# A change to a kernel

A Trainium2 kernel in Tile for eight cores. Each change is traced through the code before it is run; then its result is given, and at the end why.

## The inputs

From the reference program:

~~~python
kernel_name = 'mk_metaformer_d1_conv_nchw128_r4_de9199'
_drawn_inputs = setup_float32
def setup_float32(seed: int=0):
    np.random.seed(seed)
    _w = jnp.asarray
    def _rec_inputs():
        import jax
        import jax.numpy as jnp
        _gk = jax.random.key(0)
        x = -7.109e-05 + 0.9999 * jax.random.normal(jax.random.fold_in(_gk, 1), (8, 32, 64, 64), jnp.float32)
        return x
    x = _rec_inputs()
    def _L0_conv_setup():
        import jax, jax.numpy as jnp
        import numpy as np
        HEADS = 4
        DIM_HEAD = 32
        LN_EPS = 1e-05
        key = jax.random.key(0)
        k1, k2, k3 = jax.random.split(key, 3)
        B, C, T, F = (8, 32, 64, 64)
        hidden = HEADS * DIM_HEAD
        x = jax.random.normal(k1, (B, C, T, F), dtype=jnp.float32)
        w_qkv = jax.random.normal(k2, (hidden * 3, C), dtype=jnp.float32) * (1.0 / np.sqrt(C))
        b_qkv = jnp.zeros((hidden * 3,), dtype=jnp.float32)
        w_out = jax.random.normal(k3, (C, hidden), dtype=jnp.float32) * (1.0 / np.sqrt(hidden))
        b_out = jnp.zeros((C,), dtype=jnp.float32)
        g_ln = jnp.ones((C,), dtype=jnp.float32)
        return {'x': x, 'w_qkv': w_qkv, 'b_qkv': b_qkv, 'w_out': w_out, 'b_out': b_out, 'g_ln': g_ln}
    _L0_conv_all = _L0_conv_setup()
    _L0_conv_in = {k: v for k, v in _L0_conv_all.items() if k in ('w_qkv', 'b_qkv', 'w_out', 'b_out', 'g_ln')}
    del _L0_conv_all
    def _L0_ffn_setup():
        import jax, jax.numpy as jnp
        import numpy as np
        B, N, D, C, E, K = (8, 2048, 32, 32, 8, 2)
        key = jax.random.key(0)
        k0, k1, k2 = jax.random.split(key, 3)
        x = jax.random.normal(k0, (B, N, D), dtype=jnp.float32)
        router_w = jax.random.normal(k1, (D, E), dtype=jnp.float32) * 0.05
        router_b = jnp.zeros((E,), dtype=jnp.float32)
        expert_w = jax.random.normal(k2, (E, D, C), dtype=jnp.float32) * (1.0 / np.sqrt(D))
        expert_b = jnp.zeros((E, C), dtype=jnp.float32)
        return {'x': x, 'router_w': router_w, 'router_b': router_b, 'expert_w': expert_w, 'expert_b': expert_b}
    _L0_ffn_all = _L0_ffn_setup()
    _L0_ffn_in = {k: v for k, v in _L0_ffn_all.items() if k in ('router_w', 'router_b', 'expert_w', 'expert_b')}
    del _L0_ffn_all
    return {'x': x, 'L0_conv_w_qkv': _L0_conv_in['w_qkv'], 'L0_conv_b_qkv': _L0_conv_in['b_qkv'], 'L0_conv_w_out': _L0_conv_in['w_out'], 'L0_conv_b_out': _L0_conv_in['b_out'], 'L0_conv_g_ln': _L0_conv_in['g_ln'], 'L0_ffn_router_w': _L0_ffn_in['router_w'], 'L0_ffn_router_b': _L0_ffn_in['router_b'], 'L0_ffn_expert_w': _L0_ffn_in['expert_w'], 'L0_ffn_expert_b': _L0_ffn_in['expert_b']}
def setup_float32(seed=0):
    import zlib
    import numpy as np
    out = dict(_drawn_inputs(seed))
    spreads = {'L0_conv_b_qkv': (0.0, 2.0),
     'L0_conv_b_out': (0.0, 0.1),
     'L0_conv_g_ln': (1.0, 0.2),
     'L0_ffn_router_b': (0.0, 0.1),
     'L0_ffn_expert_b': (0.0, 0.1)}
    factors = {'L0_conv_w_qkv': 8.0, 'L0_conv_w_out': 8.0}
    for name, (base, spread) in spreads.items():
        noise = np.random.default_rng([zlib.crc32(name.encode()), seed]).standard_normal(out[name].shape)
        drawn = base * np.exp(spread * noise) if base else spread * noise
        out[name] = jnp.asarray(drawn.astype(out[name].dtype))
    for name, factor in factors.items():
        out[name] = (out[name] * factor).astype(out[name].dtype)
    return out
def setup_inputs():
    return {k: jnp.asarray(v).astype(jnp.bfloat16) for k, v in setup_float32(0).items()}
~~~

## The kernel

This version passes the check below.

~~~python
import numpy as np
import ml_dtypes
import concourse.bass as bass
from concourse import mybir
from concourse.libnrt import logical_to_physical_core_id, PhysicalAddress
from concourse.replica_groups import get_dma_mask_from_physical
F32 = mybir.dt.float32
F32R = mybir.dt.float32r
BF = mybir.dt.bfloat16
I32 = mybir.dt.int32
ACT = mybir.ActivationFunctionType
ALU = mybir.AluOpType
AX = mybir.AxisListType
ENG = mybir.EngineType
LN_EXP_SET = 6
NORM2_LIMIT = 160.0
def input_shard_spec():
    return {"x": (("core_a", "core_b", "hbm"), None, None, None)}
def kernel(tc, ins, outs):
    nc = tc.nc
    x_d = ins["x"]
    wqkv, bqkv = ins["L0_conv_w_qkv"], ins["L0_conv_b_qkv"]
    wout, bout, gln = ins["L0_conv_w_out"], ins["L0_conv_b_out"], ins["L0_conv_g_ln"]
    rw, rb = ins["L0_ffn_router_w"], ins["L0_ffn_router_b"]
    ew, eb = ins["L0_ffn_expert_w"], ins["L0_ffn_expert_b"]
    out = outs[0]
    p = np.arange(128)
    eye = np.eye(128)
    bdg = (p[:, None] // 32 == p[None, :] // 32).astype(np.float64)
    cen = eye - bdg / 32.0
    gm = (p[:, None] // 32 == np.arange(4)[None, :]).astype(np.float64)
    z = np.zeros((128, 44))
    for i in range(44):
        if i % 16 >= 12:
            z[:, i] = gm[:, i % 16 - 12]
    last = (p % 32 == 31).astype(np.float64)[:, None]
    sel = np.zeros((128, 4, 128))
    for t in range(4):
        for g in range(4):
            sel[32 * g + 4 * t + p // 32, t, p] = 1.0
    coef = np.ones((128, 2, 33))
    coef[:, 0, 32], coef[:, 1, 32] = 6.0 / 38.4, 0.0
    perm = ((p[:, None] % 32) * 4 + p[:, None] // 32 == p[None, :]).astype(np.float64)
    egm = (p[:, None] // 8 == np.arange(16)[None, :]).astype(np.float64)
    consts = np.concatenate([cen, bdg / 32.0, eye, gm, z, last, coef.reshape(128, 66), egm, perm], axis=1)
    NCB = consts.shape[1]
    cb_d = nc.inline_tensor(consts.astype(ml_dtypes.bfloat16), name="cst_b")
    se_d = nc.inline_tensor(sel.reshape(128, 512).astype(ml_dtypes.bfloat16), name="cst_e")
    with tc.sbuf_pool(name="per", bufs=1) as P, tc.sbuf_pool(name="wk", bufs=3) as W, \
            tc.psum_pool(name="pa", bufs=1) as PA0, tc.psum_pool(name="pb", bufs=3) as PB, \
            tc.psum_pool(name="pc", bufs=1) as PC:
        turn = []
        def PA(shape):
            turn.append(0)
            return PA0.tile(shape, F32, name="a%d" % (len(turn) % 2))
        nc.scalar.add_instruction(mybir.InstLoadActFuncSet(
            name=nc.get_next_instruction_name(), act_func_set_id=LN_EXP_SET, ins=[], outs=[]))
        wz = P.tile([128, 512], BF, name="wz")
        nc.vector.memset(wz[:], 0.0)
        xv = x_d[:, :, :, :].rearrange("b c (g t) f -> (b g) c (t f)", g=4)
        x = P.tile([128, 1024], BF, name="x")
        cb = P.tile([128, NCB], BF, name="cb")
        nc.sync.dma_start(out=x[:, 0:512], in_=xv[:, :, 0:512])
        nc.scalar.dma_start(out=cb[:], in_=cb_d[:, :])
        wb3 = P.tile([128, 3, 33], BF, name="wb3")
        nc.sync.dma_start(out=x[:, 512:1024], in_=xv[:, :, 512:1024])
        nc.scalar.dma_start(out=wb3[:, :, 0:32], in_=wqkv[:, :].rearrange("(s p) c -> p s c", s=3))
        nc.sync.dma_start(out=wb3[:, :, 32:33], in_=bqkv[:].rearrange("(s p) -> p s", s=3).unsqueeze(2))
        won = P.tile([32, 128], BF, name="won")
        nc.sync.dma_start(out=won[:], in_=wout[:, :])
        sel = P.tile([128, 4, 128], BF, name="sel")
        nc.sync.dma_start(out=sel[:].rearrange("p a b -> p (a b)"), in_=se_d[:, :])
        cenb, bdgb, ident = (cb[:, 128 * i:128 * i + 128] for i in range(3))
        gmb, zb, lastb = cb[:, 384:388], cb[:, 388:432], cb[:, 432:433]
        coef = cb[:, 433:499].rearrange("p (s c) -> p s c", s=2)
        egmb, permb = cb[:, 499:515], cb[:, 515:643]
        bog = P.tile([128, 2], BF, name="bog")
        nc.sync.dma_start(out=bog[:, 0:1], in_=bout[:].unsqueeze(0).unsqueeze(2).to_broadcast([4, 32, 1]))
        nc.sync.dma_start(out=bog[:, 1:2], in_=gln[:].unsqueeze(0).unsqueeze(2).to_broadcast([4, 32, 1]))
        rwr = P.tile([128, 8], BF, name="rwr")
        nc.sync.dma_start(out=rwr[:], in_=rw[:, :].unsqueeze(0).to_broadcast([4, 32, 8]))
        rbt = P.tile([128, 8], BF, name="rbt")
        nc.sync.dma_start(out=rbt[:], in_=rb[:].unsqueeze(0).to_broadcast([128, 8]))
        ebr = P.tile([128, 32], BF, name="ebr")
        nc.sync.dma_start(out=ebr[:], in_=eb[:, :].unsqueeze(0).to_broadcast([16, 8, 32]))
        ewr = P.tile([128, 8, 32], BF, name="ewr")
        for g in range(4):
            nc.gpsimd.dma_start(out=ewr[32 * g:32 * g + 32, :, :], in_=ew[:, :, :].rearrange("e d c -> d e c"))
        eps1 = P.tile([128, 1], F32, name="eps1")
        nc.vector.memset(eps1[:], 1e-6)
        eps2 = P.tile([128, 1], F32, name="eps2")
        nc.vector.memset(eps2[:], 1e-5)
        onec = P.tile([128, 1], BF, name="onec")
        nc.vector.memset(onec[:], 1.0)
        xt = P.tile([128, 32, 32], BF, name="xt")
        nc.gpsimd.memset(xt[:, :, 31:32], 1.0)
        order = tc.manual_schedule(engines={ENG.PE, ENG.Activation, ENG.DVE, ENG.Pool})
        order.__enter__()
        def warm(wd, n):
            for _ in range(n):
                nc.tensor.matmul(wd, wz[:, 0:128], wz[:, 0:wd.shape[-1]], start=True, stop=True)
        wd0 = PC.tile([128, 512], F32, name="pt")
        warm(wd0[:], 5)
        xl = P.tile([128, 1024], BF, name="xl")
        wT = P.tile([128, 2, 128], BF, name="wT")
        wr = P.tile([128, 2, 4, 32], BF, name="wr")
        halves = [slice(0, 512), slice(512, 1024)]
        parts = [slice(0, 256), slice(256, 512), slice(512, 1024)]
        sq = P.tile([128, 1024], BF, name="sq")
        xcs = [PB.tile([128, 512], F32, name="b") for _ in range(3)]
        vas = [PA([128, 512]) for _ in range(2)]
        lns = [P.tile([128, q.stop - q.start], F32, name="ln1%d" % q.start) for q in parts]
        rss = [P.tile([128, q.stop - q.start], F32, name="rs1%d" % q.start) for q in parts]
        def ln_1(i):
            nc.scalar.activation(lns[i][:], vas[i][:, 0:parts[i].stop - parts[i].start], ACT.Ln, bias=eps1[:, 0:1])
        def exp_1(i):
            nc.scalar.activation(rss[i][:], lns[i][:], ACT.Exp, scale=-0.5)
        def mul_1(i):
            nc.vector.tensor_tensor(xl[:, parts[i]], xcs[i][:, 0:parts[i].stop - parts[i].start], rss[i][:], ALU.mult)
        for i in range(2):
            nc.tensor.matmul(xcs[i][:, 0:256], cenb, x[:, parts[i]], start=True, stop=True)
            nc.scalar.activation(sq[:, parts[i]], xcs[i][:, 0:256], ACT.Square)
        nc.tensor.matmul(xcs[2][:], cenb, x[:, parts[2]], start=True, stop=True)
        for i in range(2):
            nc.tensor.matmul(vas[i][:, 0:256], bdgb, sq[:, parts[i]], start=True, stop=True)
        ln_1(0)
        ln_1(1)
        exp_1(0)
        exp_1(1)
        nc.vector.tensor_copy(wr[:], wb3[:, 0:2, 0:32].unsqueeze(2).to_broadcast([128, 2, 4, 32]))
        wsq = P.tile([128, 2, 33], BF, name="wsq")
        wsf = P.tile([128, 2, 33], F32, name="wsf")
        wn2 = P.tile([128, 2], F32, name="wn2")
        bad = P.tile([128, 2], BF, name="bad")
        flag = P.tile([1, 1], I32, name="flag")
        nc.gpsimd.tensor_tensor(wsq[:], wb3[:, 0:2, :], coef, ALU.mult)
        nc.gpsimd.tensor_tensor(wsf[:], wsq[:], wb3[:, 0:2, :], ALU.mult)
        tp = PC.tile([128, 288], F32, name="pt")
        for i in range(2):
            nc.tensor.matmul(tp[:, 128 * i:128 * i + 128], wr[:, i].rearrange("p g c -> p (g c)"), ident, start=True, stop=True)
        xcb = P.tile([128, 512], BF, name="xcb")
        nc.vector.tensor_copy(xcb[:], xcs[2][:])
        nc.vector.tensor_tensor(sq[:, parts[2]], xcb[:], xcb[:], ALU.mult)
        vas.append(PA([128, 512]))
        nc.tensor.matmul(tp[:, 256:288], won[:], cenb[0:32, 0:32], start=True, stop=True)
        nc.tensor.matmul(vas[2][:], bdgb, sq[:, parts[2]], start=True, stop=True)
        ln_1(2)
        exp_1(2)
        mul_1(0)
        nc.vector.tensor_copy(wT[:].rearrange("p a b -> p (a b)"), tp[:, 0:256])
        mul_1(1)
        wom = P.tile([128, 4, 32], BF, name="wom")
        nc.vector.scalar_tensor_tensor(wom[:], tp[:, 256:288].unsqueeze(1).to_broadcast([128, 4, 32]), 32.0 ** -0.5 / 4096.0,
                                       gmb.unsqueeze(2).to_broadcast([128, 4, 32]), ALU.mult, ALU.mult)
        nc.vector.reduce_sum(wn2[:], wsf[:], AX.X)
        bqf = P.tile([128, 1], F32, name="bqf")
        nc.vector.tensor_copy(bqf[:], wb3[:, 0, 32:33])
        nc.vector.tensor_scalar(bad[:], wn2[:], NORM2_LIMIT, None, ALU.is_ge)
        wqT, wkT = wT[:, 0, :], wT[:, 1, :]
        bocg = P.tile([128, 1], F32, name="bocg")
        boc = bocg[:, 0:1]
        glf = P.tile([128, 1], F32, name="glf")
        wvr = P.tile([128, 4, 32], BF, name="wvr")
        gx = P.tile([128, 4, 33], BF, name="gx")
        nc.gpsimd.tensor_copy(gx[:, :, 32:33], lastb.unsqueeze(1).to_broadcast([128, 4, 1]))
        nc.gpsimd.tensor_tensor(wvr[:, :, 0:31], wb3[:, 2, 0:31].unsqueeze(1).to_broadcast([128, 4, 31]),
                                wb3[:, 2, 31:32].unsqueeze(1).to_broadcast([128, 4, 31]), ALU.subtract)
        nc.gpsimd.tensor_copy(wvr[:, :, 31:32], wb3[:, 2, 32:33].unsqueeze(1).to_broadcast([128, 4, 1]))
        nc.gpsimd.tensor_copy(glf[:], bog[:, 1:2])
        rww = P.tile([128, 288], BF, name="rww")
        nc.gpsimd.tensor_tensor(rww[:, 0:32].rearrange("p (g e) -> p g e", g=4), rwr[:].unsqueeze(1).to_broadcast([128, 4, 8]),
                                gmb.unsqueeze(2).to_broadcast([128, 4, 8]), ALU.mult)
        nc.gpsimd.tensor_copy(rww[:, 32:288].rearrange("p (o e) -> p o e", e=8), ewr[:].rearrange("p e o -> p o e"))
        cgr = P.tile([128, 128], F32R, name="cgr")
        nc.gpsimd.tensor_scalar(cgr[:], cenb, glf[:, 0:1], None, ALU.mult)
        gmn = P.tile([128, 4], BF, name="gmn")
        nc.gpsimd.tensor_scalar(gmn[:], gmb, 1.0 / 32.0, None, ALU.mult)
        dgr = P.tile([128, 128], F32R, name="dgr")
        nc.gpsimd.tensor_scalar(dgr[:], permb, glf[:, 0:1], None, ALU.mult)
        ebd = P.tile([128, 4, 32, 4], BF, name="ebd")
        for t in range(4):
            nc.gpsimd.tensor_tensor(ebd[:, t], ebr[:].unsqueeze(2).to_broadcast([128, 32, 4]),
                                    egmb[:, 4 * t:4 * t + 4].unsqueeze(1).to_broadcast([128, 32, 4]), ALU.mult)
        cwx = P.tile([128, 288], BF, name="cwx")
        cwl = P.tile([128, 32], BF, name="cwl")
        cwt = P.tile([128, 288], F32R, name="cwt")
        qe = P.tile([128, 4, 1024], BF, name="qe")
        qn = P.tile([128, 4, 1024], BF, name="qn")
        pts = P.tile([128, 128], BF, name="pts")
        rk = P.tile([128, 1], F32, name="rk")
        mo = P.tile([128, 32], BF, name="mo")
        def grp(g):
            return slice(32 * g, 32 * g + 32)
        def q_mm(h, g2):
            qc = PA([128, 2, 512])
            for i in range(2):
                g = 2 * g2 + i
                nc.tensor.matmul(qc[:, i, :], wqT[grp(g), :], xl[grp(g), halves[h]], start=True, stop=True)
            return qc
        def q_act(h, g2, qc):
            nc.scalar.activation(qe[:, 2 * g2:2 * g2 + 2, halves[h]], qc[:], ACT.Exp, bias=bqf[:, 0:1])
        def q_exp(h, g2):
            q_act(h, g2, q_mm(h, g2))
        def q_sums(h):
            sp = PB.tile([128, 128], F32, name="b")
            for t in range(4):
                for g in range(4):
                    nc.tensor.matmul(sp[grp(g), :], zb[:, 12 - 4 * t:44 - 4 * t],
                                     qe[:, g, 512 * h + 128 * t:512 * h + 128 * t + 128], start=t == 0, stop=t == 3)
            return sp
        def q_ln(sp):
            lq = W.tile([128, 128], F32, name="lq")
            nc.scalar.activation(lq[:], sp[:], ACT.Ln)
            return lq
        def q_recip(lq):
            rq = W.tile([128, 128], BF, name="rq")
            nc.scalar.activation(rq[:], lq[:], ACT.Exp, scale=-1.0)
            return rq
        def q_spread(rq, *gs):
            rp = [PB.tile([128, 512], F32, name="b") for _ in gs]
            for t in range(4):
                for i, g in enumerate(gs):
                    nc.tensor.matmul(rp[i][:, 128 * t:128 * t + 128], sel[grp(g), t, :], rq[grp(g), :], start=True, stop=True)
            return rp
        def q_norm(h, g, rp):
            nc.vector.tensor_tensor(qn[:, g, halves[h]], rp[:], qe[:, g, halves[h]], ALU.mult)
        def k_mm(hh, g2):
            kp = PA([128, 2, 4, 128])
            for t in range(4):
                b = 128 * (4 * hh + t)
                for i in range(2):
                    g = 2 * g2 + i
                    nc.tensor.matmul(kp[:, i, t, :], xl[grp(g), b:b + 128], wkT[grp(g), :], start=True, stop=True)
            return kp
        def k_act(kp):
            ke = W.tile([128, 2, 4, 128], BF, name="ke")
            nc.scalar.activation(ke[:], kp[:], ACT.Exp)
            return ke
        def k_sums(pt, hh, g2, ke):
            for t in range(4):
                for i in range(2):
                    j = (2 * t + i) % 4
                    end = hh == 1 and g2 == 1 and t >= 2
                    nc.tensor.matmul(pt[grp(j), 0:128], xt[:, 16 * hh + 4 * t + 2 * g2 + i, :], ke[:, i, t, :], start=False, stop=end)
        def bound_pe():
            bdp = PB.tile([1, 1], F32, name="b")
            nc.tensor.matmul(bdp[:], onec[:], bad[:, 0:1], start=True, stop=False)
            nc.tensor.matmul(bdp[:], onec[:], bad[:, 1:2], start=False, stop=True)
            nc.vector.tensor_scalar(flag[:], bdp[:], 0.0, None, ALU.is_gt)
        def shifted_attention():
            wbd = P.tile([128, 2, 4, 128], BF, name="wbd")
            for i in range(2):
                nc.vector.tensor_tensor(wbd[:, i], wT[:, i].unsqueeze(1).to_broadcast([128, 4, 128]),
                                        gmb.unsqueeze(2).to_broadcast([128, 4, 128]), ALU.mult)
            wqb, wkb = (wbd[:, i].rearrange("p g m -> p (g m)") for i in range(2))
            ones = P.tile([128, 128], BF, name="ones")
            nc.vector.memset(ones[:], 1.0)
            mk8 = P.tile([128, 8], F32, name="mk8")
            for g in range(4):
                for h in range(2):
                    kc = PB.tile([128, 512], F32, name="b")
                    nc.tensor.matmul(kc[:], wbd[:, 1, g, :], xl[:, halves[h]], start=True, stop=True)
                    nc.vector.reduce_max(mk8[:, 2 * g + h:2 * g + h + 1], kc[:], AX.X)
            mk = P.tile([128, 1], BF, name="mk")
            nc.vector.reduce_max(mk[:], mk8[:], AX.X)
            mkp = PB.tile([1, 128], F32, name="b")
            nc.tensor.matmul(mkp[:], mk[:], ident, start=True, stop=True)
            nmk = P.tile([128, 128], BF, name="nmk")
            nc.vector.memset(nmk[:], 0.0)
            nc.vector.tensor_scalar(nmk[0:1, :], mkp[:], -1.0, None, ALU.mult)
            bqp = PB.tile([1, 128], BF, name="b")
            nc.tensor.transpose(bqp[:], wb3[:, 0, 32:33], ident)
            bqr = P.tile([128, 128], BF, name="bqr")
            nc.vector.memset(bqr[:], 0.0)
            nc.vector.tensor_copy(bqr[0:1, :], bqp[:])
            mq = P.tile([128, 8, 16], BF, name="mq")
            nmq = P.tile([128, 1024], BF, name="nmq")
            nc.vector.memset(nmq[:], 0.0)
            for t in range(8):
                qp = PB.tile([128, 512], F32, name="b")
                nc.tensor.matmul(qp[:], ones[:], bqr[:].unsqueeze(1).to_broadcast([128, 4, 128]), start=True, stop=False)
                nc.tensor.matmul(qp[:], xl[:, 128 * t:128 * t + 128], wqb, start=False, stop=True)
                nc.vector.reduce_max(mq[:, t, :], qp[:].rearrange("p (a d) -> p a d", d=32), AX.X)
            for h in range(2):
                mqp = PB.tile([16, 512], BF, name="b")
                for t in range(4):
                    nc.tensor.transpose(mqp[:, 128 * t:128 * t + 128], mq[:, 4 * h + t, :], ident)
                nc.vector.tensor_scalar(nmq[0:16, halves[h]], mqp[:], -1.0, None, ALU.mult)
            for h in range(2):
                for g in range(4):
                    qc = PB.tile([128, 512], F32, name="b")
                    nc.tensor.matmul(qc[:], sel[:, g, :], nmq[:, halves[h]], start=True, stop=False)
                    nc.tensor.matmul(qc[:], wbd[:, 0, g, :], xl[:, halves[h]], start=False, stop=True)
                    nc.scalar.activation(qe[:, g, halves[h]], qc[:], ACT.Exp, bias=bqf[:, 0:1])
            rf = P.tile([128, 512], F32, name="rf")
            rq = P.tile([128, 512], BF, name="rq5")
            for h in range(2):
                sp = PB.tile([128, 512], F32, name="b")
                for g in range(4):
                    nc.tensor.matmul(sp[grp(g), :], zb[:, 12:44], qe[:, g, halves[h]], start=True, stop=True)
                nc.vector.tensor_scalar(rf[:], sp[:], 0.5, None, ALU.max)
                nc.scalar.activation(rf[:], rf[:], ACT.Ln)
                nc.scalar.activation(rq[:], rf[:], ACT.Exp, scale=-1.0)
                for g in range(4):
                    rp = PB.tile([128, 512], F32, name="b")
                    nc.tensor.matmul(rp[:], sel[grp(g), 0, :], rq[grp(g), :], start=True, stop=True)
                    nc.vector.tensor_tensor(qn[:, g, halves[h]], rp[:], qe[:, g, halves[h]], ALU.mult)
            pp = PC.tile([128, 512], F32, name="pt")
            for t in range(8):
                kp = PB.tile([128, 512], F32, name="b")
                nc.tensor.matmul(kp[:], ones[:], nmk[:].unsqueeze(1).to_broadcast([128, 4, 128]), start=True, stop=False)
                nc.tensor.matmul(kp[:], xl[:, 128 * t:128 * t + 128], wkb, start=False, stop=True)
                ke = W.tile([128, 512], BF, name="kes")
                nc.scalar.activation(ke[:], kp[:], ACT.Exp)
                nc.tensor.matmul(pp[:], xt[:, 4 * t:4 * t + 4, :].rearrange("p g c -> p (g c)"), ke[:], start=t == 0, stop=t == 7)
            for j in range(4):
                nc.vector.tensor_copy(pts[grp(j), :], pp[grp(j), 128 * j:128 * j + 128])
        def m_chain(n=0):
            mp = PB.tile([128, 512], F32, name="b")
            warm(mp[:, 256:512], n)
            for h in range(4):
                nc.tensor.matmul(mp[grp(h), 0:33], pts[:, grp(h)], gx[:, h, :], start=True, stop=True)
            nc.vector.reciprocal(rk[:], mp[:, 32:33])
            nc.vector.tensor_scalar(mo[:], mp[:, 0:32], rk[:, 0:1], None, ALU.mult)
        def attention():
            pt = PC.tile([128, 512], F32, name="pt")
            def idle(n):
                for _ in range(n):
                    nc.tensor.matmul(pt[:, 256:512], wz[:, 0:128], wz[:, 0:256], start=False, stop=False)
            nc.tensor.matmul(pt[:], wz[:, 0:128], wz[:], start=True, stop=False)
            kp = k_mm(0, 0)
            ke00 = k_act(kp)
            idle(1)
            ra, rb = q_spread(rq0, 0, 1)
            q_norm(0, 0, ra)
            q_norm(0, 1, rb)
            idle(3)
            sp = q_sums(1)
            lq1 = q_ln(sp)
            kp = k_mm(0, 1)
            ke01 = k_act(kp)
            (rc,) = q_spread(rq0, 2)
            q_norm(0, 2, rc)
            idle(1)
            kp = k_mm(1, 0)
            rq1 = q_recip(lq1)
            ke10 = k_act(kp)
            (rd,) = q_spread(rq0, 3)
            q_norm(0, 3, rd)
            k_sums(pt, 0, 0, ke00)
            kp = k_mm(1, 1)
            ke11 = k_act(kp)
            ra, rb = q_spread(rq1, 0, 1)
            q_norm(1, 0, ra)
            q_norm(1, 1, rb)
            k_sums(pt, 0, 1, ke01)
            (rc,) = q_spread(rq1, 2)
            idle(1)
            q_norm(1, 2, rc)
            k_sums(pt, 1, 0, ke10)
            idle(2)
            (rd,) = q_spread(rq1, 3)
            k_sums(pt, 1, 1, ke11)
            nc.vector.tensor_copy(pts[:], pt[:, 0:128])
            q_norm(1, 3, rd)
            m_chain(4)
        wd = PA([128, 512])
        warm(wd[:, 0:256], 9)
        q_exp(0, 0)
        wd = PB.tile([128, 256], F32, name="b")
        warm(wd[:], 2)
        mul_1(2)
        gxp = PB.tile([128, 128], F32, name="b")
        nc.tensor.matmul(gxp[:], wvr[:].rearrange("p j c -> p (j c)"), wom[:].rearrange("p h c -> p (h c)"), start=True, stop=True)
        q_exp(0, 1)
        bound_pe()
        xtp = PC.tile([128, 32, 32], BF, name="pt")
        for t in range(8):
            nc.tensor.transpose(xtp[:, 4 * t:4 * t + 4, :].rearrange("p g c -> p (g c)"), xl[:, 128 * t:128 * t + 128], ident)
        nc.vector.tensor_copy(gx[:, :, 0:32], gxp[:].rearrange("p (h c) -> p h c", h=4))
        q_exp(1, 0)
        need = nc.values_load(flag[0:1, 0:1], engines=(ENG.PE, ENG.Activation, ENG.DVE), min_val=0, max_val=1)
        nc.vector.tensor_copy(xt[:, :, 0:31], xtp[:, :, 0:31])
        cwp = PB.tile([128, 512], F32, name="b")
        warm(cwp[:, 0:256], 2)
        nc.tensor.matmul(cwp[:, 0:288], cenb, rww[:], start=True, stop=True)
        nc.tensor.matmul(cwp[:, 288:289], cenb, bog[:, 0:1], start=True, stop=True)
        nc.vector.tensor_copy(cwx[:], cwp[:, 0:288])
        nc.vector.tensor_tensor(cwl[:], cwp[:, 0:32], cwx[:, 0:32], ALU.subtract)
        nc.vector.tensor_scalar(cwt[:], cwp[:, 0:288], glf[:, 0:1], None, ALU.mult)
        nc.vector.tensor_copy(bocg[:, 0:1], cwp[:, 288:289])
        qc = q_mm(1, 1)
        sp = q_sums(0)
        lq0 = q_ln(sp)
        rq0 = q_recip(lq0)
        q_act(1, 1, qc)
        with tc.If(need, preferred_fallthrough_block=False) as cmp:
            shifted_attention()
            m_chain()
        with cmp.Else():
            attention()
        tmp = P.tile([128, 1024], F32R, name="tmp")
        gT = P.tile([128, 2, 128], BF, name="gT")
        ys = P.tile([128, 8, 1024], BF, name="ys")
        zt = P.tile([128, 8, 1024], BF, name="zt")
        G = [128, 4, 4, 8]
        class Half:
            def __init__(self, h):
                self.h, self.s = h, halves[h]
            def proj(self):
                self.op = PB.tile([128, 512], F32, name="b")
                for g in range(4):
                    nc.tensor.matmul(self.op[grp(g), :], mo[:], qn[:, g, self.s], start=True, stop=True)
            def square2(self):
                self.sq2 = W.tile([128, 512], BF, name="sq2")
                nc.scalar.activation(self.sq2[:], self.op[:], ACT.Square, bias=boc)
            def var2(self):
                self.va = PA([128, 512])
                nc.tensor.matmul(self.va[:], bdgb, self.sq2[:], start=True, stop=True)
            def ln2(self):
                self.ln = W.tile([128, 512], F32, name="ln512")
                nc.scalar.activation(self.ln[:], self.va[:], ACT.Ln, bias=eps2[:, 0:1])
            def exp2(self):
                self.rs = W.tile([128, 512], F32, name="rs512")
                nc.scalar.activation(self.rs[:], self.ln[:], ACT.Exp, scale=-0.5)
            def norm2(self):
                nc.vector.scalar_tensor_tensor(tmp[:, self.s], self.op[:], boc, self.rs[:], ALU.add, ALU.mult)
            def center(self):
                self.tc = PB.tile([128, 512], F32, name="b")
                nc.tensor.matmul(self.tc[:], cenb, x[:, self.s], start=True, stop=False)
            def center_tmp(self):
                nc.tensor.matmul(self.tc[:], cgr[:], tmp[:, self.s], start=False, stop=True)
            def square3(self):
                self.sq3 = W.tile([128, 512], BF, name="sq3")
                nc.scalar.activation(self.sq3[:], self.tc[:], ACT.Square)
            def logits_x(self):
                self.lv = PB.tile([128, 4, 36], F32, name="b") if self.h else wd[:, 0:144].rearrange("p (t c) -> p t c", t=4)
                for t in range(4):
                    c = slice(512 * self.h + 128 * t, 512 * self.h + 128 * t + 128)
                    nc.tensor.matmul(self.lv[:, t, 0:32], x[:, c], cwx[:, 0:32], start=t == 0, stop=False)
                    nc.tensor.matmul(self.lv[:, t, 0:32], x[:, c], cwl[:], start=False, stop=False)
            def logits(self):
                for t in range(4):
                    c = slice(512 * self.h + 128 * t, 512 * self.h + 128 * t + 128)
                    nc.tensor.matmul(self.lv[:, t, 0:32], tmp[:, c], cwt[:, 0:32], start=False, stop=t == 3)
            def var3(self):
                for t in range(4):
                    nc.tensor.matmul(self.lv[:, t, 32:36], self.sq3[:, 128 * t:128 * t + 128], gmn[:], start=True, stop=True)
            def dev3(self):
                l3 = W.tile([128, 4, 4], F32, name="l3")
                nc.scalar.activation(l3[:], self.lv[:, :, 32:36], ACT.Ln, bias=eps2[:, 0:1])
                self.r3 = W.tile([128, 4, 4], F32, name="r3")
                nc.scalar.activation(self.r3[:], l3[:], ACT.Exp, scale=-0.5)
            def experts_x(self, u, g2):
                y = PA([128, 2, 2, 256])
                for k in range(2):
                    for i in range(2):
                        b = 512 * self.h + 128 * (2 * u + k)
                        g = grp(2 * g2 + i)
                        nc.tensor.matmul(y[:, i, k, :], x[g, b:b + 128], cwx[g, 32:288], start=k == 0, stop=False)
                return y
            def experts(self, u, g2, y=None):
                y = y or self.experts_x(u, g2)
                for k in range(2):
                    for i in range(2):
                        b = 512 * self.h + 128 * (2 * u + k)
                        g = grp(2 * g2 + i)
                        nc.tensor.matmul(y[:, i, k, :], tmp[g, b:b + 128], cwt[g, 32:288], start=False, stop=k == 1)
                return y
            def copy(self, u, g2, y, dve=False):
                k = 4 * self.h + 2 * u
                d = ys[:, k:k + 2].rearrange("p t (g c) -> p g t c", g=4)[:, 2 * g2:2 * g2 + 2]
                if dve:
                    nc.vector.tensor_copy(d, y[:])
                else:
                    nc.scalar.copy(d, y[:])
            def scores(self):
                lr = W.tile(G, F32, name="lr")
                nc.vector.tensor_tensor(lr[:], self.lv[:, :, 0:32].rearrange("p t (g e) -> p t g e", e=8),
                                        self.r3[:].unsqueeze(3).to_broadcast(G), ALU.mult)
                self.lg = W.tile(G, F32, name="lg")
                nc.vector.tensor_tensor(self.lg[:], lr[:], rbt[:].unsqueeze(1).unsqueeze(2).to_broadcast(G), ALU.add)
            def tops(self):
                self.mx = W.tile([128, 4, 4, 8], F32, name="mx")
                for t in range(4):
                    for g in range(4):
                        nc.vector.max(self.mx[:, t, g, :], self.lg[:, t, g, :])
            def shifted(self):
                m1, m2 = self.mx[:, :, :, 0:1], self.mx[:, :, :, 1:2]
                self.dd = W.tile([128, 4, 4, 9], F32, name="dd")
                nc.vector.tensor_tensor(self.dd[:, :, :, 8:9], m2, m1, ALU.subtract)
                self.d2 = W.tile(G, F32, name="d2")
                nc.gpsimd.tensor_tensor(self.d2[:], self.lg[:], m2.to_broadcast(G), ALU.subtract)
                nc.vector.tensor_tensor(self.dd[:, :, :, 0:8], self.lg[:], m1.to_broadcast(G), ALU.subtract)
            def exps(self):
                self.ex = W.tile([128, 4, 4, 9], F32, name="ex")
                nc.scalar.activation(self.ex[:], self.dd[:], ACT.Exp)
            def gates(self):
                dn = W.tile([128, 4, 4], F32, name="dn")
                nc.vector.tensor_scalar(dn[:], self.ex[:, :, :, 8], 1.0, None, ALU.add)
                em = W.tile(G, F32, name="em")
                nc.vector.scalar_tensor_tensor(em[:], self.d2[:], 0.0, self.ex[:, :, :, 0:8], ALU.is_ge, ALU.mult)
                nc.vector.reciprocal(dn[:], dn[:])
                dr = W.tile([128, 4, 4], F32, name="dr")
                nc.vector.tensor_tensor(dr[:], dn[:], self.r3[:], ALU.mult)
                self.gr = W.tile(G, BF, name="gr")
                nc.vector.tensor_tensor(self.gr[:], em[:], dr[:].unsqueeze(3).to_broadcast(G), ALU.mult)
                self.gt = W.tile(G, BF, name="gt")
                nc.gpsimd.tensor_tensor(self.gt[:], em[:], dn[:].unsqueeze(3).to_broadcast(G), ALU.mult)
            def times(self, t, eng):
                k = 4 * self.h + t
                eng.tensor_tensor(zt[:, k, :].rearrange("p (o g e) -> p g o e", g=4, e=8),
                                  ys[:, k, :].rearrange("p (g o e) -> p g o e", g=4, e=8),
                                  self.gr[:, t].unsqueeze(2).to_broadcast([128, 4, 32, 8]), ALU.mult)
            def turn_pe(self):
                self.gtp = PC.tile([128, 128], BF, name="pt")
                nc.tensor.transpose(self.gtp[:], self.gt[:].rearrange("p t g e -> p (t g e)"), ident)
            def turn_copy(self):
                nc.scalar.copy(gT[:, self.h], self.gtp[:])
        class Chunk:
            def __init__(self, s):
                self.s, self.w = s, s.stop - s.start
            def residual(self):
                self.bank = PB.tile([128, 512], F32, name="b")
                self.fp = self.bank[:, 0:self.w]
                nc.tensor.matmul(self.fp, permb, x[:, self.s], start=True, stop=False)
                nc.tensor.matmul(self.fp, dgr[:], tmp[:, self.s], start=False, stop=False)
            def idle(self, n):
                for _ in range(n):
                    nc.tensor.matmul(self.bank[:, 256:512], wz[:, 0:128], wz[:, 0:256], start=False, stop=False)
            def bias(self, last=False):
                for i in range(self.w // 128):
                    k = self.s.start // 128 + i
                    nc.tensor.matmul(self.fp[:, 128 * i:128 * i + 128], ebd[:, k % 4].rearrange("p c g -> p (c g)"), gT[:, k // 4],
                                     start=False, stop=last and i == self.w // 128 - 1)
            def add(self, i, last=False):
                k = self.s.start // 128 + i
                for e in range(8):
                    nc.tensor.matmul(self.fp[:, 128 * i:128 * i + 128], zt[:, k, :].rearrange("p (m e) -> p m e", e=8)[:, :, e],
                                     ident, start=False, stop=last and e == 7)
            def finish(self):
                f = own[:, self.s]
                nc.scalar.copy(f, self.fp)
                return f
        chunks = [slice(256 * i, 256 * i + 256) for i in range(4)]
        own = P.tile([128, 1024], BF, name="own")
        recv = [P.tile([128, 8, c.stop - c.start], BF, name="recv%d" % c.start) for c in chunks]
        A, B = Half(0), Half(1)
        C = [Chunk(c) for c in chunks]
        wd = PC.tile([128, 512], F32, name="pt")
        def idle(n, open=False):
            if not open:
                warm(wd[:, 256:512], n)
                return
            for _ in range(n):
                nc.tensor.matmul(wd[:, 256:512], wz[:, 0:128], wz[:, 0:256], start=False, stop=False)
        wd = PC.tile([128, 512], F32, name="pt")
        def idle(n, open=False):
            if not open:
                warm(wd[:, 256:512], n)
                return
            for _ in range(n):
                nc.tensor.matmul(wd[:, 256:512], wz[:, 0:128], wz[:, 0:256], start=False, stop=False)
        A.proj()
        A.square2()
        B.proj()
        B.square2()
        A.center()
        idle(2)
        A.var2()
        A.ln2()
        A.exp2()
        A.logits_x()
        idle(2, True)
        B.var2()
        B.ln2()
        B.exp2()
        idle(2, True)
        y00 = A.experts_x(0, 0)
        idle(2, True)
        y01 = A.experts_x(0, 1)
        A.norm2()
        A.center_tmp()
        A.experts(0, 0, y00)
        A.logits()
        A.square3()
        B.norm2()
        A.copy(0, 0, y00, True)
        B.center()
        A.var3()
        B.center_tmp()
        A.experts(0, 1, y01)
        A.dev3()
        B.square3()
        C[0].residual()
        B.logits_x()
        C[0].idle(2)
        B.logits()
        A.copy(0, 1, y01)
        B.var3()
        A.scores()
        B.dev3()
        y10 = A.experts(1, 0)
        C[0].idle(1)
        A.copy(1, 0, y10)
        A.tops()
        y11 = A.experts(1, 1)
        C[0].idle(4)
        A.shifted()
        A.exps()
        A.copy(1, 1, y11)
        B.scores()
        A.gates()
        A.times(1, nc.gpsimd)
        A.times(0, nc.vector)
        y00 = B.experts(0, 0)
        C[0].idle(4)
        B.copy(0, 0, y00)
        B.tops()
        B.shifted()
        A.turn_pe()
        y01 = B.experts(0, 1)
        C[0].add(0)
        B.copy(0, 1, y01)
        A.turn_copy()
        B.exps()
        A.times(2, nc.vector)
        A.times(3, nc.gpsimd)
        y10 = B.experts(1, 0)
        C[0].bias()
        B.copy(1, 0, y10)
        B.gates()
        y11 = B.experts(1, 1)
        C[0].add(1, True)
        C[1].residual()
        C[1].bias()
        fin = [C[0].finish()]
        B.copy(1, 1, y11)
        C[1].add(0)
        B.times(0, nc.vector)
        C[2].residual()
        B.times(1, nc.vector)
        B.turn_pe()
        B.turn_copy()
        C[2].add(0)
        C[1].add(1, True)
        C[2].bias()
        C[2].add(1, True)
        B.times(2, nc.vector)
        fin.append(C[1].finish())
        fin.append(C[2].finish())
        C[3].residual()
        C[3].bias()
        C[3].add(0)
        B.times(3, nc.vector)
        C[3].add(1, True)
        fin.append(C[3].finish())
        order.__exit__(None, None, None)
        pid = nc.sync.partition_id()
        with tc.collective(replica_groups=[list(range(8))], shared_outs=[r[:] for r in recv], sems=len(chunks)) as cc:
            for arm in tc.SwitchCoreId([ENG.Pool], n=128):
                rank = arm.logical % 8
                base = arm.logical - rank
                me = arm.pa.phys
                if rank:
                    to = logical_to_physical_core_id(base)
                    pa = PhysicalAddress.from_phys(to)
                    for i in range(len(chunks)):
                        cc.remote_dma(recv[i][:, rank, :], fin[i], remote_sem=cc.sems[i], pid=pa.pnc,
                                      routing_id=pa.rid, dma_engine_mask=get_dma_mask_from_physical(me, to))
                else:
                    n = sum(bin(get_dma_mask_from_physical(logical_to_physical_core_id(base + r), me)).count("1")
                            for r in range(1, 8))
                    cc.wait_entry_barrier(synchronizes=[r[:] for r in recv])
                    for i in range(len(chunks)):
                        cc.wait_inc(cc.sems[i], n, acquire=[recv[i][:]])
        ov = out[:, :, :, :].rearrange("b c t f -> b (c t f)").rearrange("b (p j) -> p b j", p=128)
        with tc.If(pid == 0):
            for i, s in enumerate(chunks):
                if i == len(chunks) - 1:
                    nc.sync.dma_start(out=ov[:, 0, 512:1024], in_=own[:, 512:1024])
                nc.sync.dma_start(out=ov[:, 1:8, s], in_=recv[i][:, 1:8, :])
                if i == 1:
                    nc.sync.dma_start(out=ov[:, 0, 0:512], in_=own[:, 0:512])
~~~

## The check

Each version is built for the chip and then run in the instruction-level simulator with its race detector on. The run must end, and the outputs must be finite and agree with the reference within bounds. A version can fail by a data race, a semaphore race, a deadlock, NaN or inf, wrong values, a read of memory that it has not written, or a refusal by the build. The simulator fills memory that was never written with NaN and refuses most reads of bytes that still belong to an earlier tile. Tile gives a tile its slot at its first write; tiles of one tag take their slots in the order in which the code first writes them, while other ready work may be reordered; a deadlock over slots is found when the kernel is built. The race detector takes semaphore waits and drains, with what follows from them, as order. Queue order serves between TensorE's matmuls and transposes, except in the row-tile case below; on another engine it does not order a compute instruction's write after an earlier compute instruction's read, whatever the distance. It also counts as data races, when nothing orders them, two engines on one PSUM bank and 32-partition quadrant, reads included; two matmuls from different row tiles of one tiling mode into one bank and quadrant; and two Pool instructions in which different Q7 cores both read or both write the same 16 partitions, the cores being counted from each operand's start partition. A wait on an engine's compute instruction covers its earlier compute instructions. Most reads of SBUF or PSUM bytes last written under another tensor's name are refused, padding included.

## Change 1, to the kernel above

~~~diff
--- before.py
+++ after.py
@@ -480,9 +480,10 @@
                                         self.r3[:].unsqueeze(3).to_broadcast(G), ALU.mult)
                 self.lg = W.tile(G, F32, name="lg")
                 nc.vector.tensor_tensor(self.lg[:], lr[:], rbt[:].unsqueeze(1).unsqueeze(2).to_broadcast(G), ALU.add)
-            def tops(self):
-                self.mx = W.tile([128, 4, 4, 8], F32, name="mx")
-                for t in range(4):
+            def tops(self, ts=range(4)):
+                if 0 in ts:
+                    self.mx = W.tile([128, 4, 4, 8], F32, name="mx")
+                for t in ts:
                     for g in range(4):
                         nc.vector.max(self.mx[:, t, g, :], self.lg[:, t, g, :])
             def shifted(self):
@@ -605,55 +606,56 @@
         A.copy(1, 0, y10)
         A.tops()
         y11 = A.experts(1, 1)
-        C[0].idle(4)
+        C[1].residual()
+        C[0].idle(2)
         A.shifted()
         A.exps()
         A.copy(1, 1, y11)
         B.scores()
+        B.tops(range(2))
         A.gates()
         A.times(1, nc.gpsimd)
         A.times(0, nc.vector)
         y00 = B.experts(0, 0)
-        C[0].idle(4)
+        C[2].residual()
         B.copy(0, 0, y00)
-        B.tops()
+        B.tops(range(2, 4))
         B.shifted()
+        y01 = B.experts(0, 1)
+        C[0].idle(2)
+        B.copy(0, 1, y01)
         A.turn_pe()
-        y01 = B.experts(0, 1)
+        y10 = B.experts(1, 0)
         C[0].add(0)
-        B.copy(0, 1, y01)
+        B.exps()
         A.turn_copy()
-        B.exps()
         A.times(2, nc.vector)
-        A.times(3, nc.gpsimd)
-        y10 = B.experts(1, 0)
-        C[0].bias()
         B.copy(1, 0, y10)
         B.gates()
+        B.times(2, nc.gpsimd)
         y11 = B.experts(1, 1)
+        C[0].bias()
         C[0].add(1, True)
-        C[1].residual()
         C[1].bias()
+        C[1].add(0)
         fin = [C[0].finish()]
+        A.times(3, nc.vector)
         B.copy(1, 1, y11)
-        C[1].add(0)
+        C[3].residual()
         B.times(0, nc.vector)
-        C[2].residual()
-        B.times(1, nc.vector)
         B.turn_pe()
         B.turn_copy()
+        C[1].add(1, True)
+        B.times(1, nc.vector)
+        C[2].bias()
         C[2].add(0)
-        C[1].add(1, True)
-        C[2].bias()
+        fin.append(C[1].finish())
+        B.times(3, nc.vector)
         C[2].add(1, True)
-        B.times(2, nc.vector)
-        fin.append(C[1].finish())
+        C[3].bias()
         fin.append(C[2].finish())
-        C[3].residual()
-        C[3].bias()
-        C[3].add(0)
-        B.times(3, nc.vector)
-        C[3].add(1, True)
+        C[3].add(1)
+        C[3].add(0, True)
         fin.append(C[3].finish())
         order.__exit__(None, None, None)
         pid = nc.sync.partition_id()
~~~

### Trace

1. The hunks, in order.
   - `tops(self, ts=range(4))`: the `W.tile` of tag `mx` is made only if `0 in ts`, and the outer loop runs over `ts`.
   - After `y11 = A.experts(1, 1)`: `C[1].residual()` (PB, tag `b`) moves up, and `C[0].idle(4)` becomes 2.
   - `B.tops` is split around `A.gates` and two `times`.
   - `C[2].residual()` replaces an idle block after `B.experts(0, 0)`.
   - `A.turn_pe` (PC, tag `pt`), `B.exps` and `A.turn_copy` change places; `C[0].bias` moves behind `y11`.
   - `A.times(3)` goes from Pool to DVE and `B.times(2)` from DVE to Pool (`zt` slices 3 and 6).
   - `C[3].residual()` moves in front of `B.turn_pe`; chunk 3 ends with `add(1)` and then `add(0, True)`.
   - The places of the `fin` appends are touched.

2. The `mx` split. `A.tops()` has ts = 0..3, makes a tile and does 16 `max` instructions. `B.tops(range(2))` contains 0, so it makes B's tile and writes t=0,1. `B.tops(range(2, 4))` makes none and writes t=2,3 through the same `self.mx`. Could `B.shifted` read an unwritten `mx[:, 2:4]`? The second call stands directly before `B.shifted()`, so all 16 rows are written under that name. Its input `self.lg` comes from `B.scores()`, one line above the first part. Tag `mx` has three slots for two tiles.

3. PB slots, three of tag `b`. First writes in the tail run A.op, B.op, A.tc, B.tc, C0, B.lv, C1, C2, C3. That sequence is the same as before; only the distances change.
   - B.tc, C0 and B.lv follow the release of A.op (`A.norm2`), B.op (`B.norm2`) and A.tc (`A.square3`), all unchanged.
   - C1 needs one of B.tc, C0, B.lv back. B.tc's last reader is `B.square3`, on Activation directly behind `A.dev3`. It needs only `B.center_tmp`, earlier on PE. No Activation work in front of it waits for C1, so C1 gets its slot.

4. C2 is now written straight after `B.experts(0, 0)`, with C0, B.lv and C1 holding the slots. Can B.lv be released without a PE instruction behind C2? Its readers are `B.dev3` (columns 32:36, Activation) and `lr` in `B.scores` (DVE). DVE runs A.scores, A.tops, A.shifted, B.scores. `A.shifted` needs A's `lg` and `mx`; `B.scores` needs B's logits and `r3`. The PE producers `B.logits` and `B.var3` were issued long before. No edge returns to C2, so PE only stalls for a while.

5. C3 is first written after `fin = [C[0].finish()]`, while C0, C1 and C2 are live. It needs `C[0].finish`, an Activation copy that waits for `C[0].add(1, True)` on PE, in front of C3.
   - Activation work before that finish is A.exps, A.copy(1,1), B.copy(0,0), B.copy(0,1), B.exps, A.turn_copy, B.copy(1,0). All feed from PE work before C3: B.experts(1,0) precedes it, and so does A.turn_pe.
   - `B.exps` waits for `B.shifted` on DVE, which needs nothing later on PE.
   - `C[0].add(1)` reads `zt[:, 1]` from Pool's `A.times(1)`, early on that queue.
   The cycle sought is absent.

6. The `a0`/`a1` tags have one slot each, taken in turn. The PA calls keep their order: A's y00, y01, y10, y11, then B's four. B y00 needs A.copy(1,0), B y01 needs A.copy(1,1), B y10 needs B.copy(0,0), B y11 needs B.copy(0,1). For the last, Activation has `B.copy(0, 1, y01)` before B.exps, so y11 waits for nothing behind itself. A.copy(1,1) stands behind A.exps, which needs A.shifted only.

7. The `pt` slot. `wd` holds A.lv until `A.scores` and `A.dev3`. `A.turn_pe` then takes it; `gt` comes from Pool in `A.gates`. `B.turn_pe` waits for `A.turn_copy`, which Activation runs before B.copy(1,0). `C[0].bias` reads `gT[:, 0]` and comes after that copy in the text; `C[2].bias` and `C[3].bias` read `gT[:, 1]` after `B.turn_copy`.

8. Is each `zt` slice written before its add? C0 reads 0 (DVE) and 1 (Pool). C1 reads 2, written by DVE before B.gates, then 3, now by DVE after B.gates and before `C[1].add(1, True)`. C2 reads 4 and 5, from `B.times(0)` and `B.times(1)`, both before their adds. C3 does `add(1)` first, k=7, from `B.times(3)` on DVE; then `add(0, True)`, k=6, from Pool.
   Pool's `B.times(2)` needs `ys[:, 6]`, hence B.copy(1,1), which Activation runs behind C0.finish. That finish needs `A.times(1)`, earlier on Pool, so no loop forms. Pool operands are SBUF, start at partition 0 and cover 128, so each Q7 core keeps its own sixteen.

9. Accumulation flags. Each residual sets start over its 256 columns, clearing the bank bits; all later writes have start=False. The PSUM page of the Trainium skill says that a matmul without first_mm adds where the bit is set and overwrites where it is clear. `C[0].idle(2)` into columns 256:512 therefore writes zeros, not stale data, and those columns are never read. Chunk 3's sums have the same terms, each added once; only the order of its two column blocks changes.
   The stop now falls on columns 0:128 instead of 128:256. The page says last_mm has no observable effect, and the reader `finish` follows both adds. Chunk groups lie in separate banks.

10. Bank sharing between engines: C2 enters B.lv's bank after DVE and Activation reads, C3 enters C0's bank after the finish read, and Tile places waits for both releases. Residuals, adds and bias are full 128-row matmuls, so no row tiles mix in those banks. Experts keep bank `i` for row group `2 * g2 + i`, unchanged.

11. Output order. `fin` is [C0], then C1, C2, C3: index i still pairs with `recv[i]` and `cc.sems[i]`. The finishes write disjoint `own` slices. `W` tags `gr`, `gt`, `em` see two tiles each in three slots, so the late `A.times(3)` still reads A's `gr`.

12. Weighing: no step leaves a fault. The riskiest new access is `C[3].residual()` taking the third PB slot while C1 and C2 stay open; `fin = [C[0].finish()]` standing above it closes that. A slot deadlock would be the first failure if one were missed. The forecast is a pass.

Verdict before the run: it passes the check (chance of passing: 90 in 100).

### Result

The version read memory that it had not written, or went out of bounds.

~~~text
concourse.bass_interp.WorkerFailure: Worker process crashed during simulation: 1 (exit code 1), 2 (exit code 1), 3 (exit code 1), 4 (exit code 1), 5 (exit code 1), 6 (exit code 1), 7 (exit code 1), 8 (exit code 1)
Worker 1 raised RuntimeError: Attempt to read data for sbuf tensor ys_720 (id: 84) accessed memory that's partially uninitialized
(The other workers' errors are in this exception's `raised`, and on stderr.)
~~~

## Trying a fix

The message names tensor `ys_720`, read while partly uninitialized; it gives no slice. `B.copy(1, 0, y10)` and `B.copy(1, 1, y11)` both have h=1, u=1, so k=6: the first writes row groups 0 and 1 of `ys[:, 6:8]`, the second groups 2 and 3. The change puts `B.times(2, nc.gpsimd)` behind `B.gates()`, in front of the second copy. It reads all four groups of `ys[:, 6]`, of which 512 of 1024 columns have no earlier writer in the code. Dependencies follow code order, so Tile adds no wait for a write that comes later; step 8 assumed one. A repair has to put this read behind `B.copy(1, 1, y11)`. Moving the Pool line keeps its engine; moving the copy would disturb Activation's order. Every other `times` follows both copies of its slice.

~~~diff
--- before.py
+++ after.py
@@ -633,5 +633,4 @@
         B.copy(1, 0, y10)
         B.gates()
-        B.times(2, nc.gpsimd)
         y11 = B.experts(1, 1)
         C[0].bias()
@@ -642,4 +641,5 @@
         A.times(3, nc.vector)
         B.copy(1, 1, y11)
+        B.times(2, nc.gpsimd)
         C[3].residual()
         B.times(0, nc.vector)
~~~

Both writers of `ys[:, 6]` now precede the Pool read, so it waits for them. `B.copy(1, 1, y11)` stands behind `C[0].finish()`, which needs only Pool's earlier `A.times(1)`; B's `gt` for `B.turn_pe` is earlier on Pool too, so no loop forms. `zt[:, 6]` is still written before `C[3].add(0, True)`. No tile or slot is added. The remaining risk is a fault elsewhere in the reordered tail that the early read hid. Chance of passing: 93 in 100.

The patched version passed the check.

The pass confirms that the late writer was the fault and that no other fault showed behind it; the patched version was not run on a chip. The patch cures it and gives up no valid overlap, and the multiply stays on Pool. The forecast's `C[0].finish()` "needs only Pool's earlier `A.times(1)`" is false: it also needs DVE's `A.times(0)` and, through `C[0].bias()`, A's `gt` and `A.turn_copy()`, all issued earlier.

## Why change 1 failed

The rule comes from Tile's tracing: a read depends only on writes that the code has already issued. Before the change, `B.times(2, nc.vector)` stood below both copies of its slice and waited for them. On a chip (not run) the early multiply would take whatever bytes lie there and put wrong numbers in `zt[:, 6]`, which `C[3].add(0, True)` sums: harm, not only a checker's objection.

The trace in hindsight. Step 8 went wrong. It says that Pool's `B.times(2)` "needs `ys[:, 6]`, hence B.copy(1,1), which Activation runs behind C0.finish". That names the right buffer and the right writer, but assumes that the need creates a wait. The textual order was never compared. The edge runs the other way, copy after multiply, and the search for a loop started from a wait that does not exist.

Evaluating `k = 4 * self.h + 2 * u` and the group slice for both copies, then placing them against the call, would have shown the hole. Step 8 checked that each `zt` slice is written before its add, but not that each `ys` slice is written before its `times`. Step 12's ranking inherited the error.

To carry over. When a hand reordering under Tile moves a consumer earlier in the text or one of its producers later, list every partial write that makes up its operand and check that each one is issued above it; a producer issued below becomes a write after the read, not a wait.
